# A change to a kernel

A Trainium2 kernel in raw Bass. Each change is traced through the code before it is run; then its result is given, and at the end why.

## The inputs

From the reference program:

~~~python
kernel_name = 'mk_adj_resnorm_d1_adj_512_e4be7f'
_drawn_inputs = setup_inputs
def setup_inputs(seed: int = 0):
    np.random.seed(seed)
    _w = jnp.asarray
    def _rec_inputs():
        import jax
        import jax.numpy as jnp
        _gk = jax.random.key(seed)
        x = 7.22e-05 + 1 * jax.random.normal(jax.random.fold_in(_gk, 1), (16, 1024, 512), jnp.float32)
        _a = jax.random.bernoulli(jax.random.fold_in(_gk, 2), 0.015625, (1024, 1024))
        _a = jnp.logical_or(_a, jnp.swapaxes(_a, -1, -2))
        _a = jnp.logical_or(_a, jnp.eye(1024, dtype=bool))
        _af = _a.astype(jnp.float32)
        adj = _af
        return x, adj
    x, adj = _rec_inputs()
    def _L0_gnn_setup():
        import jax, jax.numpy as jnp
        import numpy as np
        B, N, D = (8, 2048, 512)
        key = jax.random.key(seed)
        k1, k2, k3, k4, k5 = jax.random.split(key, 5)
        neuron_states = jax.random.normal(k1, (B, N, D), dtype=jnp.float32)
        adjacency = jax.random.randint(k2, (N, N), 0, 2).astype(jnp.float32)
        scale = 1.0 / np.sqrt(D)
        Wq = jax.random.normal(k3, (D, D), dtype=jnp.float32) * scale
        Wk = jax.random.normal(k4, (D, D), dtype=jnp.float32) * scale
        Wv = jax.random.normal(k5, (D, D), dtype=jnp.float32) * scale
        return {'neuron_states': neuron_states, 'adjacency': adjacency, 'Wq': Wq, 'Wk': Wk, 'Wv': Wv}
    _L0_gnn_all = _L0_gnn_setup()
    _L0_gnn_in = {k: v for k, v in _L0_gnn_all.items() if k in ('Wq', 'Wk', 'Wv', )}
    del _L0_gnn_all
    return {
        "x": x,
        "adj": adj,
        "L0_gnn_Wq": _L0_gnn_in["Wq"],
        "L0_gnn_Wk": _L0_gnn_in["Wk"],
        "L0_gnn_Wv": _L0_gnn_in["Wv"],
    }
def setup_inputs(seed=0):
    import zlib
    import numpy as np
    out = dict(_drawn_inputs(seed))
    spreads = {}
    factors = {}
    for name, (base, spread) in spreads.items():
        noise = np.random.default_rng([zlib.crc32(name.encode()), seed]).standard_normal(out[name].shape)
        drawn = base * np.exp(spread * noise) if base else spread * noise
        out[name] = jnp.asarray(drawn.astype(out[name].dtype))
    for name, factor in factors.items():
        out[name] = (out[name] * factor).astype(out[name].dtype)
    return out
~~~

## The kernel

This version passes the check below. Parts that the changes do not touch are left out, as marked.

~~~python
from contextlib import ExitStack
import concourse.bass as bass
from concourse import mybir
F32 = mybir.dt.float32
BF16 = mybir.dt.bfloat16
F32R = mybir.dt.float32r
ALU = mybir.AluOpType
ACT = mybir.ActivationFunctionType
AX = mybir.AxisListType
P = 128
BANK = 512
DMA = 16
EPS = 1e-5
X11, X12, X22, S1, S2, S3, S4 = range(7)
B11, B21, B22, T1, T2, T3, T4 = range(7)
LEFT = {1: X11, 2: X12, 3: S4, 4: X22, 5: S1, 6: S2, 7: S3}
RIGHT = {1: B11, 2: B21, 3: B22, 4: T4, 5: T1, 6: T2, 7: T3}
# ... lines 18 to 25 stand in the diff
    MT = N // P
    HALVES = N // BANK
    Q = 32
    HT = MT // 2
    assert D == BANK and HALVES == 2 and KD == 4 and MT == 8
# ... lines 31 to 37 stand in the diff
    CRING = 3
    RRING = 4
    with ExitStack() as ctx:
        def sb(name, shape, dt):
            return ctx.enter_context(nc.sbuf_tensor(name, shape, dt))
        def sem(name):
            return ctx.enter_context(nc.semaphore(name))
        x_hi = sb("x_hi", [P, 7, 2, BANK], F32R)
        x_lo = sb("x_lo", [P, 7, 2, BANK], F32R)
        yv = sb("yv", [P, 14 * 2 * BANK], F32R)
        aw = sb("aw", [P, 14 * BANK], F32R)
        rel = sb("rel", [P, MT, N], F32)
        scr = sb("scr", [P, 6, N], F32)
        squares = sb("squares", [P, SQRING, BANK], F32)
        square_sum = sb("square_sum", [P, HALVES, BANK], F32)
        v_raw = sb("v_raw", [P, 4, BANK], F32)
# ... lines 54 to 63 left out
        banks = ctx.enter_context(nc.psum_tensor("banks", [P, 8, BANK], F32))
        bank = [banks[:, i, :] for i in range(8)]
        wqk_loaded = [sem(f"wqk_loaded{k}") for k in range(KD)]
        wv_loaded = sem("wv_loaded")
        x_loaded = [sem(f"x_loaded{n}") for n in range(2)]
        adj_loaded = [sem(f"adj_loaded{m}") for m in range(MT)]
# ... lines 70 to 76 stand in the diff
        zeros_set = sem("zeros_set")
        w_hi_made = sem("w_hi_made")
# ... lines 79 to 89 stand in the diff
        first_sum = {q: sem(f"first_sum{q}") for q in (S1, S2, S3, S4)}
        y_done = sem("y_done")
        y_p1 = sem("y_p1")
# ... lines 93 to 145 left out
        a_hi = aw[:, 0:7 * BANK].rearrange("p (q d e) -> p q d e", q=7, d=2)
        a_lo = aw[:, 7 * BANK:14 * BANK].rearrange("p (q d e) -> p q d e", q=7, d=2)
        wv_hi, wv_lo = a_hi, a_lo
        adj_slot = {0: 0, 1: 1, 4: 2, 5: 3, 2: 4, 3: 5, 6: 0, 7: 1}
        x_raw = scr[:, 0:4, :]
        def raw_block(n, d):
            return x_raw[:, 2 * d:2 * d + 2, n * BANK:(n + 1) * BANK]
        x21_raw = raw_block(1, 0)
        raw_of = {X11: raw_block(0, 0), X12: raw_block(0, 1), X22: raw_block(1, 1)}
# ... lines 155 to 161 stand in the diff
            return rel[:, i, BANK:N]
        def c21(i):
            return rel[:, HT + i, 0:BANK]
        def c22(i):
            return rel[:, HT + i, BANK:N]
# ... lines 167 to 179 left out
        def v_block(whole, m_half, e_half, i):
            first = HT * m_half + 2 * i
            return whole[:, first:first + 2, e_half * 2 * P:(e_half + 1) * 2 * P]
        V_BLOCKS = ((0, 0), (1, 1), (1, 0), (0, 1))
# ... lines 184 to 191 left out
        square_order = []
        for pair in range(2):
# ... lines 194 to 206 left out
        w_stage = rel[:, :, :].rearrange("p m (a n) -> p (m a) n", n=BANK)
        wq_raw, wk_raw, a_sums = (w_stage[:, KD * i:KD * (i + 1), :] for i in (0, 2, 3))
        def staged(first):
            return yv[:, first * BANK:(first + KD) * BANK].rearrange("p (i n) -> p i n", n=BANK)
        wq_hi, wq_lo, wk_hi, wk_lo = (staged(first) for first in (0, 8, 12, 22))
        wv_raw = res
# ... lines 213 to 227 stand in the diff
        A_BANK = 4
        def a_block(d, e):
            return banks[:, A_BANK + 2 * d:A_BANK + 2 * d + 2, e * 2 * P:(e + 1) * 2 * P]
        def a_sum_block(i):
            return a_sums[:, i, :].rearrange("p (d e) -> p d e", d=2)
# ... lines 233 to 241 stand in the diff
        def cols(i):
            return slice(i * P, (i + 1) * P)
        block = ctx.enter_context(nc.Block())
        @block.sync
# ... lines 246 to 253 stand in the diff
                sp.dma_start(res[:, t % RRING, :], x_v[b, :, t, :]).then_inc(res_loaded[t % RRING], DMA)
# ... lines 255 to 267 stand in the diff
            def wait_stored(b, t):
                sp.wait_ge(out_stored[t % RRING], b * (2 * DMA) + (t // RRING + 1) * DMA)
            def batch(b, first, last):
                sp.wait_ge(x_split, b * 7 + 7)
# ... lines 272 to 289 stand in the diff
                load_adj(7)
                if not last:
                    sp.wait_ge(s_m21, b * HT + HT)
                    sp.wait_ge(s_m22, b * HT + HT)
                    load_x(b + 1)
                    sp.wait_ge(s_m12, b * HT + HT)
# ... lines 296 to 301 stand in the diff
                    if t > 0:
                        wait_stored(b, t - 1)
                        if t - 1 < RRING:
                            load_res(b, t - 1 + RRING)
                        elif not last:
# ... lines 307 to 315 left out
        def _(pe):
# ... lines 317 to 328 left out
            for ks, js in (((0, 1), range(KD)), ((2, 3), (0, 1)), ((2, 3), (2, 3))):
                for k in ks:
                    pe.wait_ge(w_split, 2 * k + 2)
                    for j in js:
# ... lines 333 to 337 left out
                        if k == KD - 1:
                            mm.then_inc(a_done, 1)
            def y_products(b):
                pe.wait_ge(a_loaded, b * DMA + DMA)
# ... lines 342 to 348 stand in the diff
                        if k == 1:
                            pe.wait_ge(o_taken, b * MT + (0 + j + 1))
# ... lines 351 to 367 left out
            def s_products(b, pair):
                for k in S_ROUNDS:
                    left, right = LEFT[k], RIGHT[k]
# ... lines 371 to 398 left out
            def v_products(b):
                pe.wait_ge(w_loaded, b * DMA + DMA)
                for k in V_ROUNDS:
                    left, right = LEFT[k], RIGHT[k]
# ... lines 403 to 447 left out
        def _(act):
            def x_piece(b, q, first=False):
                if q == X22:
                    act.wait_ge(x_loaded[1], b * DMA + DMA)
                elif q in (X11, X12):
                    act.wait_ge(x_loaded[0], b * DMA + DMA)
                elif first:
# ... lines 455 to 461 stand in the diff
                act.activation(wk_hi[:, k, :], wk_raw[:, k, :], ACT.Copy).then_inc(w_hi_made, 1)
            def wv_hi_piece(i):
                q = WV_PIECES[i]
                if q in WV_SUMS:
# ... lines 466 to 488 stand in the diff
                for j in range(2):
                    act.wait_ge(y_done, y_count(b, 1, j))
                    act.activation(y_p1_raw[j], y_bank["a"][j], ACT.Copy).then_inc(y_p1, 1)
            def y_blocks(b, first):
                for j in range(2):
                    act.wait_ge(y_done, y_count(b, 2, j))
# ... lines 495 to 502 stand in the diff
                for j in range(2):
                    act.wait_ge(y_t2, b * 2 + (j + 1))
                    y_hi_piece(b, T2, j, y_t2_raw[j])
                for j in range(2):
                    act.wait_ge(y_c22, b * 2 + (j + 1))
                    y_hi_piece(b, B22, j, y_b22_raw[j])
# ... lines 509 to 521 left out
            def square(b, name, i):
                act.wait_ge(masked_sem[name], b * HT + (i + 1))
                if (name, i) in firsts:
                    act.wait_ge(blocks_turned, b * HALVES + (half_of[name] + 1))
                    target = square_sum[:, half_of[name], :]
                else:
                    n = added_order.index((name, i))
                    act.wait_ge(square_added, b * ADDED + (n + 1))
                    target = squares[:, n % SQRING, :]
                act.activation(target, block_of[name](i), ACT.Square).then_inc(squared, 1)
            def chunk(b, t):
                if t < CRING:
                    act.wait_ge(s_done, b * S_COUNT + S_COUNT)
                    for masked in (s_m11, s_m22, s_m21, s_m12):
                        act.wait_ge(masked, b * HT + HT)
# ... lines 537 to 545 stand in the diff
            def v_copy(b, i):
                act.wait_ge(v_done, v_count(b, 1, i))
                act.activation(v_p1_raw[i], v_bank["a"][i], ACT.Copy).then_inc(v_p1, 1)
            def v_hi_piece(b, block, i):
                if block == (0, 0):
                    act.wait_ge(v_done, v_count(b, 2, i))
                    source = v_bank["a"][i]
                if block == (1, 1):
                    act.wait_ge(v_c22, b * 2 + (i + 1))
                    source = v_c22_raw[i]
                if block == (1, 0):
                    act.wait_ge(v_c21, b * 2 + (i + 1))
                    source = v_p1_raw[i]
                if block == (0, 1):
                    act.wait_ge(v_c12, b * 2 + (i + 1))
                    source = v_u2_raw[i]
                act.activation(v_block(v_hi, *block, i), pair_of(source), ACT.Copy).then_inc(v_hi_made, 1)
            def batch(b, first, last):
                if not first:
                    y_first(b)
                y_blocks(b, first)
                s_copy(b, 0)
                y_t1_block(b, 0)
# ... lines 569 to 578 stand in the diff
                for name, i in square_order[6:SQUARES - 1]:
                    square(b, name, i)
                v_copy(b, 0)
                square(b, *square_order[SQUARES - 1])
                v_copy(b, 1)
                chunk(b, 0)
                v_hi_piece(b, (0, 0), 0)
# ... lines 586 to 593 stand in the diff
                    for q in X_IN_TILE[0]:
                        x_piece(b + 1, q)
                for t in range(MT):
                    if t + CRING < MT:
                        chunk(b, t + CRING)
                    if not last:
# ... lines 600 to 621 stand in the diff
                dve.tensor_tensor(wq_lo[:, k, :], wq_raw[:, k, :], wq_hi[:, k, :].bitcast(F32),
                                  ALU.subtract).then_inc(w_split, 1)
# ... lines 624 to 639 stand in the diff
                    dve.tensor_tensor(a_raw_of[T3], a_block(1, 1), a12_raw, ALU.subtract).then_inc(a_sum, 1)
                if q == T2:
                    dve.wait_ge(a_sum, a_sum_place[T1])
                    dve.tensor_tensor(a_raw_of[T2], a_block(1, 1), a_raw_of[T1], ALU.subtract).then_inc(a_sum, 1)
                if q == T4:
                    dve.wait_ge(a_sum, a_sum_place[T2])
# ... lines 646 to 669 stand in the diff
                                  ALU.subtract).then_inc(y_split[q], 1)
            def y_first(b):
                bb = y_bank["b"]
                for j in range(2):
                    dve.wait_ge(y_p1, b * 2 + (j + 1))
                    dve.wait_ge(y_done, y_count(b, 5, j))
# ... lines 676 to 689 stand in the diff
                    dve.tensor_tensor(y_t2_raw[j], bb[j], y_c11_raw[j], ALU.add).then_inc(y_t2, 1)
                    y_lo_piece(b, T3, j, bb[j])
                for j in range(2):
                    y_lo_piece(b, T2, j, y_t2_raw[j])
                for j in range(2):
                    dve.wait_ge(y_done, y_count(b, 7, j))
                    dve.tensor_tensor(y_b22_raw[j], c[j], y_b22_raw[j], ALU.add).then_inc(y_c22, 1)
                for j in range(2):
                    dve.wait_ge(y_q, b * 2 + (j + 1))
                    dve.wait_ge(y_done, y_count(b, 3, j))
# ... lines 700 to 712 stand in the diff
                for i in tiles:
                    dve.wait_ge(adj_loaded[i], b * DMA + DMA)
                    dve.wait_ge(s_done, s_count(b, 2, i))
                    dve.tensor_tensor(c11(i), a[i % 2], adj_of(i, 0), ALU.mult).then_inc(s_m11, 1)
                for i in tiles:
                    if pair == 0:
                        dve.wait_ge(y_t1, b * 2 + (i + 1))
                        dve.wait_ge(y_split[B22], b * 2 + (i + 1))
                    dve.wait_ge(s_done, s_count(b, 7, i))
                    dve.tensor_tensor(c22(i), c[i % 2], c21(i), ALU.add).then_inc(s_r, 1)
                for i in tiles:
# ... lines 724 to 732 stand in the diff
                    dve.tensor_tensor(c21(i), c21(i), adj_of(HT + i, 0), ALU.mult).then_inc(s_m21, 1)
                for i in tiles:
# ... lines 735 to 740 stand in the diff
            def v_lo_piece(b, block, i, source):
                dve.wait_ge(v_hi_made, b * 8 + (2 * V_BLOCKS.index(block) + i + 1))
                dve.tensor_tensor(v_block(v_lo, *block, i), pair_of(source), v_block(v_hi, *block, i).bitcast(F32),
                                  ALU.subtract).then_inc(v_split, 1)
# ... lines 745 to 777 left out
            def norms(b):
                dve.wait_ge(quads_placed, b * COPIES + COPIES)
                dve.tensor_reduce(norm2[:, :], quad_sums[:, :, :], AX.X, ALU.add).then_inc(norm2_made, 1)
            def output(b, t):
# ... lines 782 to 792 left out
                dve.tensor_scalar(var_eps[:, :], mean_var[:, 1:2], EPS, None, ALU.add).then_inc(var_made, 1)
            def normalise(b, t):
                slot = t % RRING
                dve.wait_ge(rstd_made, b * MT + (t + 1))
                dve.tensor_scalar(res[:, slot, :], res[:, slot, :], mean_var[:, 0:1], rstd[:, 0:1],
                                  ALU.subtract, ALU.mult).then_inc(normed, 1)
            def batch(b, first, last):
# ... lines 800 to 807 stand in the diff
                v_lo_piece(b, (0, 0), 0, v_bank["a"][0])
                v_lo_piece(b, (0, 0), 1, v_bank["a"][1])
# ... lines 810 to 813 left out
                v_sum(b, 5, 0)
                chunk(b, 1)
# ... lines 816 to 826 stand in the diff
                    v_lo_piece(b, (0, 1), i, v_u2_raw[i])
                chunk(b, 2)
                for t in range(MT):
                    if t == 0 and not last:
                        for q in X_IN_TILE[0]:
                            x_piece(b + 1, q)
# ... lines 833 to 835 left out
                    if not last:
                        for q in X_IN_TILE.get(t + 1, ()):
# ... lines 838 to 847 stand in the diff
            batch(B - 1, False, True)
        @block.gpsimd
        def _(pool):
# ... lines 851 to 858 left out
            def x_sum_of(b, q):
                if q == S1:
                    pool.wait_ge(x_split, b * 7 + x_place[X22])
                    pool.tensor_tensor(raw_of[S1], x21_raw, raw_of[X22], ALU.add).then_inc(x_sum, 1)
                if q == S3:
                    pool.wait_ge(x_sum, b * 4 + x_sum_place[S1])
                    pool.wait_ge(x_loaded[0], b * DMA + DMA)
                    pool.tensor_tensor(raw_of[S3], raw_of[X11], x21_raw, ALU.subtract).then_inc(x_sum, 1)
                if q == S2:
# ... lines 868 to 898 stand in the diff
                pool.tensor_tensor(y_t1_raw[j], y_b22_raw[j], y_t2_raw[j], ALU.subtract).then_inc(y_t1, 1)
            def t4_raw(b, j):
                pool.wait_ge(y_c12, b * 2 + (j + 1))
                pool.tensor_tensor(y_t4_raw[j], y_b21_raw[j], y_t2_raw[j], ALU.subtract).then_inc(y_t4, 1)
            def y_lo_piece(b, q, j, source):
                pool.wait_ge(y_hi_made[q], b * 2 + (j + 1))
                pool.tensor_tensor(y_lo[:, q, j, :], source, y_hi[:, q, j, :].bitcast(F32),
                                   ALU.subtract).then_inc(y_split[q], 1)
# ... lines 907 to 926 left out
            def s_blocks(b):
                for name, i in square_order:
                    if name == "m22" and i % 2 == 0:
                        mask22(b, i)
                        mask22(b, i + 1)
                    if (name, i) not in firsts:
                        add_square(b, name, i)
# ... lines 934 to 938 left out
                pool.tensor_tensor(rstd[:, :], var_eps[:, :], minus_half[:, 0:1], ALU.pow).then_inc(rstd_made, 1)
            def batch(b, last):
# ... lines 941 to 947 stand in the diff
                    power_var(b, t)
                    for q in sums.get(t, ()):
# ... lines 950 to 953 left out
def kernel(x, adj, L0_gnn_Wq, L0_gnn_Wk, L0_gnn_Wv):
# ... lines 955 to 970 left out
    w_kept = nc.dram_tensor("w_kept", (P, 14 * BANK), F32).ap()
# ... lines 972 to 975 left out
~~~

## The check

Each version is built for the chip and then run in the instruction-level simulator with its race detector on. The run must end, and the outputs must be finite and agree with the reference within bounds. A version can fail by a data race, a semaphore race, a deadlock, NaN or inf, wrong values, a read of memory that it has not written, or a refusal by the build. The simulator fills memory that was never written with NaN and refuses most reads of bytes that still belong to an earlier tile.

## Change 1, to the kernel above

~~~diff
--- before.py
+++ after.py
@@ -18,8 +18,8 @@
 Y_ROUNDS = (1, 5, 2, 6, 4, 7, 3)
 S_ROUNDS = (1, 6, 2, 7, 5, 4, 3)
 V_ROUNDS = (1, 6, 2, 7, 5, 4, 3)
-X_PIECES = (X22, X11, S1, X12, S3, S2, S4)
-X_SUMS = (S1, S3, S2, S4)
+X_PIECES = (X11, X22, S1, X12, S2, S3, S4)
+X_SUMS = (S1, S2, S3, S4)
 def adjacency_attention_layernorm(nc, x, xT, adj, wq, wk, wvT, a_kept, w_kept, out):
     B, N, D = x.shape
     KD = D // P
@@ -31,7 +31,6 @@
     Y_COUNT = 14
     S_COUNT = 28
     V_COUNT = 14
-    WSLOTS = 4
     IDLE_PRODUCTS = 11
     COPIES = (P // Q) ** 2
     SQRING = 2
@@ -70,7 +69,7 @@
         res_loaded = [sem(f"res_loaded{r}") for r in range(RRING)]
         out_stored = [sem(f"out_stored{r}") for r in range(RRING)]
         a_stored = sem("a_stored")
-        w_stored = [sem(f"w_stored{i}") for i in range(WSLOTS)]
+        w_stored = sem("w_stored")
         a_loaded = sem("a_loaded")
         w_loaded = sem("w_loaded")
         const_set = sem("const_set")
@@ -79,11 +78,12 @@
         w_split = sem("w_split")
         wv_sum = sem("wv_sum")
         wv_hi_made = sem("wv_hi_made")
-        wv_split = sem("wv_split")
         a_done = sem("a_done")
+        a12_copied = sem("a12_copied")
         a_sum = sem("a_sum")
         a_hi_made = sem("a_hi_made")
         a_split = sem("a_split")
+        a_t3_split = sem("a_t3_split")
         x_hi_made = sem("x_hi_made")
         x_split = sem("x_split")
         x_sum = sem("x_sum")
@@ -155,7 +155,9 @@
         raw_of.update({S1: raw_of[X22], S3: x21_raw, S2: raw_of[X22], S4: raw_of[X12]})
         x_place = {q: i + 1 for i, q in enumerate(X_PIECES)}
         x_sum_place = {q: i + 1 for i, q in enumerate(X_SUMS)}
-        X_IN_TILE = {0: (X22, X11), 1: (S1,), 2: (X12,), 3: (S3,), 4: (S2,), 5: (S4,)}
+        X_IN_TILE = {0: (X11, X22), 1: (S1,), 2: (X12,), 3: (S2,), 4: (S3,), 5: (S4,)}
+        first_raw_of = dict(raw_of)
+        first_raw_of.update({S1: rel[:, 2:4, BANK:N], S2: rel[:, HT:HT + 2, 0:BANK]})
         def c11(i):
             return rel[:, i, 0:BANK]
         def c12(i):
@@ -213,15 +215,11 @@
         def wv_block(d, e):
             return wv_raw[:, 2 * d:2 * d + 2, e * 2 * P:(e + 1) * 2 * P]
         def wv_sum_block(i):
-            return scr[:, adj_slot[2], i * BANK:(i + 1) * BANK].rearrange("p (d e) -> p d e", d=2)
+            return v_raw[:, i, :].rearrange("p (d e) -> p d e", d=2)
         wv_raw_of = {B11: wv_block(0, 0), B21: wv_block(1, 0), B22: wv_block(1, 1),
-                     T1: wv_sum_block(0), T2: wv_sum_block(1), T3: wv_block(0, 1), T4: wv_block(1, 0)}
+                     T1: wv_sum_block(0), T2: wv_sum_block(1), T3: wv_sum_block(2), T4: wv_sum_block(3)}
         WV_PIECES = (B11, B21, B22, T1, T3, T2, T4)
         WV_SUMS = (T1, T3, T2, T4)
-        wv_slot = [squares[:, :, :], square_sum[:, :, :], v_raw[:, 0:2, :], v_raw[:, 2:4, :]]
-        w_kept_v = w_kept.rearrange("p (h q n) -> p q h n", h=2, n=BANK)
-        def wv_part(i, h):
-            return wv_slot[i % WSLOTS][:, h, :].rearrange("p (d e) -> p d e", d=2)
         def w_v(w):
             return w.rearrange("(k p) d -> p k d", p=P)
         zeros = w_stage[:, KD, :].bitcast(BF16)
@@ -233,9 +231,9 @@
         a12_raw = wk_raw[:, 1, :].rearrange("p (d e) -> p d e", d=2)
         a_raw_of = {B11: a_block(0, 0), B21: a_block(1, 0), B22: a_block(1, 1),
                     T1: a_sum_block(0), T2: a_sum_block(1), T3: a_sum_block(2), T4: a_sum_block(3)}
-        A_PIECES = (B11, T1, B21, T2, T4, T3, B22)
+        A_PIECES = (B11, T1, B21, T2, T4, B22)
         A_SUMS = (T1, T3, T2, T4)
-        A_HI = (B11, B21, B22, T1, T2, T4, T3)
+        A_HI = (B11, T1, B21, B22, T2, T3, T4)
         a_place = {q: i + 1 for i, q in enumerate(A_PIECES)}
         a_hi_place = {q: i + 1 for i, q in enumerate(A_HI)}
         a_sum_place = {q: i + 1 for i, q in enumerate(A_SUMS)}
@@ -246,8 +244,8 @@
         def _(sp):
             def load_adj(m):
                 sp.dma_start(scr[:, adj_slot[m], :], adj_v[:, m, :]).then_inc(adj_loaded[m], DMA)
-            def load_x(b):
-                for n in (1, 0):
+            def load_x(b, halves=(1, 0)):
+                for n in halves:
                     rows = slice(n * BANK, (n + 1) * BANK)
                     sp.dma_start(x_raw[:, :, rows], xT_v[b, :, :, rows]).then_inc(x_loaded[n], DMA)
             def load_res(b, t):
@@ -255,13 +253,11 @@
             for k in range(KD):
                 sp.dma_start(wq_raw[:, k, :], w_v(wq)[:, k, :]).then_inc(wqk_loaded[k], DMA)
                 sp.dma_start(wk_raw[:, k, :], w_v(wk)[:, k, :]).then_inc(wqk_loaded[k], DMA)
-            load_x(0)
+            load_x(0, (0, 1))
             for h in range(2):
                 sp.dma_start(wv_raw[:, 2 * h:2 * h + 2, :], w_v(wvT)[:, 2 * h:2 * h + 2, :]).then_inc(wv_loaded, DMA)
+            load_adj(2)
             load_adj(3)
-            def store_wv(i):
-                sp.wait_ge(wv_split, i + 1)
-                sp.dma_start(w_kept_v[:, WV_PIECES[i], :, :], wv_slot[i % WSLOTS]).then_inc(w_stored[i % WSLOTS], DMA)
             def store(b, t):
                 sp.wait_ge(normed, b * MT + (t + 1))
                 sp.dma_start(out_v[b, :, t, :], res[:, t % RRING, :]).then_inc(out_stored[t % RRING], DMA)
@@ -272,18 +268,16 @@
                 for m in (0, 1, 4, 5):
                     load_adj(m)
                 if first:
-                    for i in range(7):
-                        store_wv(i)
-                    load_adj(2)
-                    sp.wait_ge(a_split, 7)
+                    sp.wait_ge(a_split, len(A_PIECES))
+                    sp.wait_ge(a_t3_split, 1)
                     sp.dma_start(a_kept, aw[:, :].bitcast(F32)).then_inc(a_stored, DMA)
+                    sp.wait_ge(w_loaded, DMA)
+                    sp.dma_start(w_kept, aw[:, :].bitcast(F32)).then_inc(w_stored, DMA)
                     for t in range(RRING):
                         load_res(0, t)
-                    for i in range(WSLOTS):
-                        sp.wait_ge(w_stored[i], 2 * DMA if i < 3 else DMA)
-                    sp.wait_ge(a_stored, DMA)
-                sp.wait_ge(y_done, b * Y_COUNT + Y_COUNT)
-                sp.dma_start(aw[:, :].bitcast(F32), w_kept).then_inc(w_loaded, DMA)
+                else:
+                    sp.wait_ge(y_done, b * Y_COUNT + Y_COUNT)
+                    sp.dma_start(aw[:, :].bitcast(F32), w_kept).then_inc(w_loaded, DMA)
                 sp.wait_ge(s_m12, b * HT + 1)
                 load_adj(6)
                 sp.wait_ge(s_m12, b * HT + 2)
@@ -296,6 +290,9 @@
                     load_adj(2)
                     load_adj(3)
                     sp.wait_ge(v_done, b * V_COUNT + V_COUNT)
+                    if first:
+                        sp.wait_ge(a_stored, DMA)
+                        sp.wait_ge(w_stored, DMA)
                     sp.dma_start(aw[:, :].bitcast(F32), a_kept).then_inc(a_loaded, DMA)
                 for t in range(MT):
                     store(b, t)
@@ -342,7 +339,10 @@
                 for k in Y_ROUNDS:
                     left, right = LEFT[k], RIGHT[k]
                     pe.wait_ge(x_split, b * 7 + x_place[left])
-                    pe.wait_ge(a_split, a_place[right])
+                    if right == T3:
+                        pe.wait_ge(a_t3_split, 1)
+                    else:
+                        pe.wait_ge(a_split, a_place[right])
                     if k == 6:
                         pe.wait_ge(a_sum, a_sum_place[T3])
                     for j in range(2):
@@ -455,7 +455,8 @@
                     act.wait_ge(first_sum[q], 1)
                 else:
                     act.wait_ge(x_sum, b * 4 + x_sum_place[q])
-                act.activation(x_hi[:, q, :, :], raw_of[q], ACT.Copy).then_inc(x_hi_made, 1)
+                raw = first_raw_of[q] if first else raw_of[q]
+                act.activation(x_hi[:, q, :, :], raw, ACT.Copy).then_inc(x_hi_made, 1)
             for k in range(KD):
                 act.wait_ge(wqk_loaded[k], 2 * DMA)
                 act.activation(wq_hi[:, k, :], wq_raw[:, k, :], ACT.Copy).then_inc(w_hi_made, 1)
@@ -466,23 +467,24 @@
                     act.wait_ge(wv_sum, WV_SUMS.index(q) + 1)
                 else:
                     act.wait_ge(wv_loaded, 2 * DMA)
-                if i >= WSLOTS:
-                    act.wait_ge(w_stored[i - WSLOTS], DMA)
-                act.activation(wv_part(i, 0).bitcast(F32R), wv_raw_of[q], ACT.Copy).then_inc(wv_hi_made, 1)
+                act.wait_ge(a_stored, DMA)
+                act.wait_ge(y_done, Y_COUNT)
+                act.activation(wv_hi[:, q, :, :], wv_raw_of[q], ACT.Copy).then_inc(wv_hi_made, 1)
             def a_hi_piece(q):
                 if q in A_SUMS:
                     act.wait_ge(a_sum, a_sum_place[q])
                 else:
                     act.wait_ge(a_done, 2 if q == B11 else KD)
                 act.activation(a_hi[:, q, :, :], a_raw_of[q], ACT.Copy).then_inc(a_hi_made, 1)
-            for q in (X22, X11, S1):
-                x_piece(0, q, True)
-            act.wait_ge(a_done, 2)
-            act.activation(a12_raw, a_block(0, 1), ACT.Copy)
-            for q in (B11, B21, B22, T1):
+            x_piece(0, X11, True)
+            a_hi_piece(B11)
+            act.activation(a12_raw, a_block(0, 1), ACT.Copy).then_inc(a12_copied, 1)
+            x_piece(0, X22, True)
+            a_hi_piece(T1)
+            x_piece(0, S1, True)
+            x_piece(0, X12, True)
+            for q in (B21, B22):
                 a_hi_piece(q)
-            x_piece(0, X12, True)
-            a_hi_piece(T2)
             def y_hi_piece(b, q, j, source):
                 act.activation(y_hi[:, q, j, :], source, ACT.Copy).then_inc(y_hi_made[q], 1)
             def y_first(b):
@@ -495,8 +497,9 @@
                     act.activation(y_c11_raw[j], y_bank["a"][j], ACT.Copy).then_inc(y_c11, 1)
                     y_hi_piece(b, B11, j, y_bank["a"][j])
                 if first:
-                    for i in range(3, 7):
-                        wv_hi_piece(i)
+                    a_hi_piece(T4)
+                    x_piece(b, S3, True)
+                    x_piece(b, S4, True)
                 for j in range(2):
                     act.wait_ge(y_done, y_count(b, 4, j))
                     y_hi_piece(b, T3, j, y_bank["b"][j])
@@ -537,9 +540,9 @@
                 else:
                     act.wait_ge(o_done, b * MT + (t - CRING + 1))
                 act.activation(chunk_hi[t % CRING], rel[:, :, cols(t)], ACT.Copy).then_inc(chunk_hi_made, 1)
-            def place_quads(b):
+            def place_quads(b, half):
                 act.wait_ge(blocks_summed, b + 1)
-                for to in range(P // Q):
+                for to in (2 * half, 2 * half + 1):
                     for of in range(P // Q):
                         act.activation(quad_sums[Q * to:Q * (to + 1), :, of], block_sums[Q * of:Q * (of + 1), to::P // Q],
                                        ACT.Copy).then_inc(quads_placed, 1)
@@ -569,10 +572,12 @@
                 s_copy(b, 1)
                 y_t1_block(b, 1)
                 y_last_block(b)
+                for name, i in square_order[0:2]:
+                    square(b, name, i)
                 if first:
-                    for i in range(WSLOTS):
-                        act.wait_ge(w_stored[i], 2 * DMA if i < 3 else DMA)
-                for name, i in square_order[0:6]:
+                    for i in range(7):
+                        wv_hi_piece(i)
+                for name, i in square_order[2:6]:
                     square(b, name, i)
                 s_copy(b, 2)
                 s_copy(b, 3)
@@ -586,8 +591,11 @@
                 chunk(b, 1)
                 v_hi_piece(b, (0, 0), 1)
                 chunk(b, 2)
-                place_quads(b)
-                for block in V_BLOCKS[1:]:
+                place_quads(b, 0)
+                for i in range(2):
+                    v_hi_piece(b, (1, 1), i)
+                place_quads(b, 1)
+                for block in V_BLOCKS[2:]:
                     for i in range(2):
                         v_hi_piece(b, block, i)
                 if not last:
@@ -600,22 +608,19 @@
                         for q in X_IN_TILE.get(t + 1, ()):
                             x_piece(b + 1, q)
             y_first(0)
-            x_piece(0, S3, True)
             x_piece(0, S2, True)
-            for q in (T4, T3):
+            for q in (T2, T3):
                 a_hi_piece(q)
-            x_piece(0, S4, True)
-            for i in range(3):
-                wv_hi_piece(i)
             batch(0, True, False)
             with act.Fori(1, B - 1) as b:
                 batch(b, False, False)
             batch(B - 1, False, True)
         @block.vector
         def _(dve):
-            def x_piece(b, q):
+            def x_piece(b, q, first=False):
+                raw = first_raw_of[q] if first else raw_of[q]
                 dve.wait_ge(x_hi_made, b * 7 + x_place[q])
-                dve.tensor_tensor(x_lo[:, q, :, :], raw_of[q], x_hi[:, q, :, :].bitcast(F32),
+                dve.tensor_tensor(x_lo[:, q, :, :], raw, x_hi[:, q, :, :].bitcast(F32),
                                   ALU.subtract).then_inc(x_split, 1)
             for k in range(KD):
                 dve.wait_ge(w_hi_made, 2 * k + 1)
@@ -624,16 +629,9 @@
                 dve.wait_ge(w_hi_made, 2 * k + 2)
                 dve.tensor_tensor(wk_lo[:, k, :], wk_raw[:, k, :], wk_hi[:, k, :].bitcast(F32),
                                   ALU.subtract).then_inc(w_split, 1)
-            def x_first_sum(q):
-                if q == S1:
-                    dve.wait_ge(x_split, x_place[X22])
-                    dve.tensor_tensor(raw_of[S1], x21_raw, raw_of[X22], ALU.add).then_inc(first_sum[S1], 1)
-                if q == S2:
-                    dve.wait_ge(x_split, x_place[S1])
-                    dve.tensor_tensor(raw_of[S2], raw_of[S1], raw_of[X11], ALU.subtract).then_inc(first_sum[S2], 1)
             def a_sum_of(q):
                 if q == T1:
-                    dve.wait_ge(a_hi_made, a_hi_place[B11])
+                    dve.wait_ge(a12_copied, 1)
                     dve.tensor_tensor(a_raw_of[T1], a12_raw, a_block(0, 0), ALU.subtract).then_inc(a_sum, 1)
                 if q == T3:
                     dve.wait_ge(a_hi_made, a_hi_place[B22])
@@ -646,24 +644,42 @@
                     dve.tensor_tensor(a_raw_of[T4], a_raw_of[T2], a_block(1, 0), ALU.subtract).then_inc(a_sum, 1)
             def a_lo_piece(q):
                 dve.wait_ge(a_hi_made, a_hi_place[q])
+                if q == B11:
+                    dve.wait_ge(a12_copied, 1)
+                if q == B21:
+                    dve.wait_ge(a_hi_made, a_hi_place[B22])
                 dve.tensor_tensor(a_lo[:, q, :, :], a_raw_of[q], a_hi[:, q, :, :].bitcast(F32),
                                   ALU.subtract).then_inc(a_split, 1)
-            x_piece(0, X22)
-            x_first_sum(S1)
-            x_piece(0, X11)
-            x_piece(0, S1)
+            x_piece(0, X11, True)
+            a_lo_piece(B11)
             a_sum_of(T1)
-            a_lo_piece(B11)
+            x_piece(0, X22, True)
             a_lo_piece(T1)
+            x_piece(0, S1, True)
+            x_piece(0, X12, True)
+            a_lo_piece(B21)
             a_sum_of(T3)
             a_sum_of(T2)
-            a_lo_piece(B21)
-            x_piece(0, X12)
-            x_first_sum(S2)
+            x_piece(0, S2, True)
             a_lo_piece(T2)
-            x_piece(0, S3)
-            x_piece(0, S2)
-            a_sum_of(T4)
+            def wv_sum_of(q):
+                if q == T1:
+                    dve.wait_ge(wv_loaded, 2 * DMA)
+                    dve.tensor_tensor(wv_raw_of[T1], wv_block(0, 1), wv_block(0, 0), ALU.subtract).then_inc(wv_sum, 1)
+                if q == T3:
+                    dve.tensor_tensor(wv_raw_of[T3], wv_block(1, 1), wv_block(0, 1), ALU.subtract).then_inc(wv_sum, 1)
+                if q == T2:
+                    dve.wait_ge(wv_sum, 1)
+                    dve.tensor_tensor(wv_raw_of[T2], wv_block(1, 1), wv_raw_of[T1], ALU.subtract).then_inc(wv_sum, 1)
+                if q == T4:
+                    dve.wait_ge(wv_sum, 3)
+                    dve.tensor_tensor(wv_raw_of[T4], wv_block(1, 0), wv_raw_of[T2], ALU.subtract).then_inc(wv_sum, 1)
+            def wv_lo_piece(i):
+                q = WV_PIECES[i]
+                dve.wait_ge(wv_hi_made, i + 1)
+                lo = dve.tensor_tensor(wv_lo[:, q, :, :], wv_raw_of[q], wv_hi[:, q, :, :].bitcast(F32), ALU.subtract)
+                if i == 6:
+                    lo.then_inc(w_loaded, DMA)
             def y_lo_piece(b, q, j, source):
                 dve.wait_ge(y_hi_made[q], b * 2 + (j + 1))
                 dve.tensor_tensor(y_lo[:, q, j, :], source, y_hi[:, q, j, :].bitcast(F32),
@@ -676,14 +692,21 @@
                     dve.tensor_tensor(y_b22_raw[j], bb[j], y_p1_raw[j], ALU.add).then_inc(y_w, 1)
             def y_blocks(b, first):
                 a, bb, c = y_bank["a"], y_bank["b"], y_bank["c"]
-                for j in range(2):
-                    y_lo_piece(b, B11, j, a[j])
-                if first:
-                    dve.wait_ge(a_split, 7)
+                if not first:
+                    for j in range(2):
+                        y_lo_piece(b, B11, j, a[j])
                 for j in range(2):
                     dve.wait_ge(y_w, b * 2 + (j + 1))
                     dve.wait_ge(y_done, y_count(b, 6, j))
                     dve.tensor_tensor(y_b21_raw[j], c[j], y_b22_raw[j], ALU.add).then_inc(y_q, 1)
+                if first:
+                    x_piece(b, S3, True)
+                    for j in range(2):
+                        y_lo_piece(b, B11, j, a[j])
+                    x_piece(b, S4, True)
+                    a_lo_piece(B22)
+                    dve.wait_ge(a_split, len(A_PIECES))
+                    dve.wait_ge(a_t3_split, 1)
                 for j in range(2):
                     dve.wait_ge(y_c11, b * 2 + (j + 1))
                     dve.wait_ge(y_hi_made[T3], b * 2 + (j + 1))
@@ -700,13 +723,16 @@
                     dve.tensor_tensor(y_b21_raw[j], a[j], y_b21_raw[j], ALU.add).then_inc(y_c12, 1)
                 for j in range(2):
                     y_lo_piece(b, B21, j, y_b21_raw[j])
-            def s_blocks(b, pair):
+            def s_blocks(b, pair, first):
                 a, bb, c = (s_bank[pair][n] for n in ("a", "b", "c"))
                 tiles = (2 * pair, 2 * pair + 1)
                 for i in tiles:
                     dve.wait_ge(s_p1, b * HT + (i + 1))
                     dve.wait_ge(s_done, s_count(b, 6, i))
                     dve.tensor_tensor(c12(i), c[i % 2], c21(i), ALU.add).then_inc(s_u2, 1)
+                if first and pair == 0:
+                    for q in WV_SUMS:
+                        wv_sum_of(q)
                 if pair == 0:
                     for j in range(2):
                         y_lo_piece(b, B22, j, y_b22_raw[j])
@@ -724,9 +750,15 @@
                     dve.wait_ge(s_r, b * HT + (i + 1))
                     dve.wait_ge(s_done, s_count(b, 5, i))
                     dve.tensor_tensor(c22(i), bb[i % 2], c22(i), ALU.add).then_inc(s_c22, 1)
+                if first and pair == 0:
+                    wv_lo_piece(0)
+                    wv_lo_piece(1)
                 for i in tiles:
                     dve.wait_ge(s_done, s_count(b, 4, i))
                     dve.tensor_tensor(c21(i), c[i % 2], c21(i), ALU.add).then_inc(s_c21, 1)
+                if first and pair == 0:
+                    wv_lo_piece(2)
+                    wv_lo_piece(3)
                 for i in tiles:
                     dve.wait_ge(adj_loaded[HT + i], b * DMA + DMA)
                     dve.wait_ge(s_c21, b * HT + (i + 1))
@@ -735,6 +767,9 @@
                     dve.wait_ge(s_u2, b * HT + (i + 1))
                     dve.wait_ge(s_done, s_count(b, 3, i))
                     dve.tensor_tensor(c12(i), bb[i % 2], c12(i), ALU.add).then_inc(s_c12, 1)
+                if first and pair == 0:
+                    for n in (4, 5, 6):
+                        wv_lo_piece(n)
                 for i in tiles:
                     dve.wait_ge(s_c12, b * HT + (i + 1))
                     dve.tensor_tensor(c12(i), c12(i), adj_of(i, 1), ALU.mult).then_inc(s_m12, 1)
@@ -800,8 +835,8 @@
                 if not first:
                     y_first(b)
                 y_blocks(b, first)
-                s_blocks(b, 0)
-                s_blocks(b, 1)
+                s_blocks(b, 0, first)
+                s_blocks(b, 1, first)
                 v_sum(b, 6, 0)
                 v_sum(b, 6, 1)
                 chunk(b, 0)
@@ -816,11 +851,11 @@
                 v_sum(b, 5, 1)
                 for i in range(2):
                     v_lo_piece(b, (1, 1), i, v_c22_raw[i])
-                norms(b)
                 for i in range(2):
                     v_sum(b, 4, i)
                 for i in range(2):
                     v_lo_piece(b, (1, 0), i, v_p1_raw[i])
+                norms(b)
                 for i in range(2):
                     v_sum(b, 3, i)
                 for i in range(2):
@@ -838,10 +873,8 @@
                             x_piece(b + 1, q)
                     normalise(b, t)
             y_first(0)
-            for q in (T4, T3):
-                a_lo_piece(q)
-            a_lo_piece(B22)
-            x_piece(0, S4)
+            a_sum_of(T4)
+            a_lo_piece(T4)
             batch(0, True, False)
             with dve.Fori(1, B - 1) as b:
                 batch(b, False, False)
@@ -868,31 +901,22 @@
                     pool.wait_ge(x_split, b * 7 + x_place[S1])
                     pool.tensor_tensor(raw_of[S2], raw_of[S1], raw_of[X11], ALU.subtract).then_inc(x_sum, 1)
                 if q == S4:
+                    pool.wait_ge(x_sum, b * 4 + x_sum_place[S2])
                     pool.wait_ge(x_split, b * 7 + x_place[X12])
-                    pool.wait_ge(x_sum, b * 4 + x_sum_place[S2])
                     pool.tensor_tensor(raw_of[S4], raw_of[X12], raw_of[S2], ALU.subtract).then_inc(x_sum, 1)
+            pool.wait_ge(x_loaded[1], DMA)
+            pool.tensor_tensor(first_raw_of[S1], x21_raw, raw_of[X22], ALU.add).then_inc(first_sum[S1], 1)
             pool.wait_ge(first_sum[S1], 1)
-            pool.wait_ge(x_loaded[0], DMA)
-            pool.wait_ge(a_split, 1)
+            pool.wait_ge(x_split, x_place[S1])
+            pool.tensor_tensor(first_raw_of[S2], first_raw_of[S1], raw_of[X11],
+                               ALU.subtract).then_inc(first_sum[S2], 1)
+            pool.wait_ge(a_hi_made, a_hi_place[T3])
+            pool.tensor_tensor(a_lo[:, T3, :, :], a_raw_of[T3], a_hi[:, T3, :, :].bitcast(F32),
+                               ALU.subtract).then_inc(a_t3_split, 1)
+            pool.wait_ge(x_split, x_place[S2])
             pool.tensor_tensor(raw_of[S3], raw_of[X11], x21_raw, ALU.subtract).then_inc(first_sum[S3], 1)
             pool.wait_ge(first_sum[S2], 1)
-            pool.wait_ge(x_split, x_place[X12])
-            pool.tensor_tensor(raw_of[S4], raw_of[X12], raw_of[S2], ALU.subtract).then_inc(first_sum[S4], 1)
-            def wv_lo_piece(i):
-                pool.wait_ge(wv_hi_made, i + 1)
-                pool.tensor_tensor(wv_part(i, 1).bitcast(F32R), wv_raw_of[WV_PIECES[i]], wv_part(i, 0),
-                                   ALU.subtract).then_inc(wv_split, 1)
-            for i in range(3):
-                wv_lo_piece(i)
-            pool.tensor_tensor(wv_raw_of[T1], wv_block(0, 1), wv_block(0, 0), ALU.subtract).then_inc(wv_sum, 1)
-            pool.wait_ge(wv_sum, 1)
-            pool.tensor_tensor(wv_raw_of[T3], wv_block(1, 1), wv_block(0, 1), ALU.subtract).then_inc(wv_sum, 1)
-            pool.tensor_tensor(wv_raw_of[T2], wv_block(1, 1), wv_raw_of[T1], ALU.subtract).then_inc(wv_sum, 1)
-            pool.wait_ge(wv_sum, 3)
-            pool.wait_ge(wv_split, 2)
-            pool.tensor_tensor(wv_raw_of[T4], wv_block(1, 0), wv_raw_of[T2], ALU.subtract).then_inc(wv_sum, 1)
-            for i in range(3, 7):
-                wv_lo_piece(i)
+            pool.tensor_tensor(raw_of[S4], raw_of[X12], first_raw_of[S2], ALU.subtract).then_inc(first_sum[S4], 1)
             def t1_raw(b, j):
                 pool.wait_ge(y_t2, b * 2 + (j + 1))
                 pool.wait_ge(y_c22, b * 2 + (j + 1))
@@ -941,7 +965,7 @@
                 y_blocks(b)
                 s_blocks(b)
                 power_norm(b)
-                sums = {} if last else {-1: (S1,), 0: (S3,), 1: (S2,), 2: (S4,)}
+                sums = {} if last else {-1: (S1,), 0: (S2,), 1: (S3,), 2: (S4,)}
                 for q in sums.get(-1, ()):
                     x_sum_of(b + 1, q)
                 for t in range(MT):
~~~

### Trace

1. The hunks, in order.
- X_PIECES becomes (X11, X22, S1, X12, S2, S3, S4), X_SUMS (S1, S2, S3, S4).
- WSLOTS and wv_split go; w_stored becomes one semaphore; a12_copied and a_t3_split appear.
- X_IN_TILE follows the new order. first_raw_of places S1 at rel[:, 2:4, 512:1024] and S2 at rel[:, 4:6, 0:512].
- wv_sum_block moves to v_raw rows 0..3; the wv slots go.
- A_PIECES drops T3 (6 entries); A_HI is reordered.
- SP: load_x(0, (0, 1)), early load_adj(2), the a_kept store, a w_kept store after w_loaded, and new waits before the a_kept reload.
- PE waits a_t3_split for T3.
- ACT: the wv high pieces go into aw; new start order; place_quads in halves.
- DVE: takes the wv sums and wv low pieces; new start order; norms moves later.
- Pool: makes the first sums S1, S2, S3, S4 and the T3 low piece.

2. x order, first batch. ACT: X11, B11, a12, X22, T1, S1, X12, B21, B22, then y_first(0), S2, T2, T3, then in y_blocks T4, S3, S4. The x order X11, X22, S1, X12, S2, S3, S4 equals X_PIECES. DVE x_piece order is X11, X22, S1, X12, S2, S3, S4: equal. The ACT high order for a is B11, T1, B21, B22, T2, T3, T4, equal to A_HI. The DVE a_lo order is B11, T1, B21, T2, T4, B22, equal to A_PIECES. Counts agree.

3. Does first_raw_of overlap something live in rel? w_stage rows are half rows: row 2m+a is rel[:, m, a*512:]. wq_raw is rows 0..3 (rel m 0,1), wk_raw rows 8..11 (m 4,5), a_sums rows 12..15 (m 6,7), zeros row 4 (rel[:, 2, 0:512]). S1 takes rows 5 and 7, used by none of these. S2 takes rel[:, 4:6, 0:512], rows 8 and 10: wk_raw[0] and wk_raw[2]. a12_raw is wk_raw[:, 1], row 9, so it is safe. Are wk_raw[0] and [2] dead when Pool writes S2? Pool waits x_split >= x_place[S1] = 3; DVE raises that after its w_split loop, and DVE's w_lo reads precede on the same engine. The wk_hi ACT reads are behind w_hi_made, on which DVE waited. That closes.

4. Later users of those rows: y raws and s copies may write rel. S1 at rel[:, 2:4, 512:] is c12 for i 2,3; c12 is written by DVE in s_blocks pair 1, far behind. S2 at rel[:, 4:6, 0:512] is c21(0), c21(1), written by s_copy on ACT. The S4 sum on Pool reads first_raw_of[S2]; ACT x_piece(S4) waits first_sum[S4], and s_copy follows it on ACT. DVE's S2 low piece is before the y blocks that s products need. Where the y raw buffers lie is in left-out lines; they cannot be judged.

5. Pool start. S1 sum: x21_raw and X22 both lie in half 1, and x_loaded[1] is waited. S2 sum: reads first S1, waited on through first_sum[S1], and X11, in half 0. x_split >= 3 includes X11's piece, made after x_loaded[0]; covered. S3 writes x21_raw in place: its old reader is the S1 sum, on Pool itself, closed by first_sum[S1]. It waits x_split >= 5. S4 writes raw_of[X12] after x_split 5 >= 4, with X12's low piece done. The DVE S3 and S4 pieces wait x_hi_made 6 and 7.

6. Deadlock question over the start. ACT B11 needs a_done 2, from PE, which needs w_split. ACT T1 needs a_sum 1: DVE makes it after X11 and B11's low, needing a_hi_made 1 and a12_copied, both earlier on ACT. ACT S1 needs Pool's first_sum, needing loads only. DVE S1, X12, B21 (waits B22's high, place 4), T3 sum, T2 sum, then S2 piece. ACT reaches B22 after a_done 4. Then ACT y_first(0) waits y_done for product round 5 (y_count(b, 1, j) is round 1, place 1).
PE round 1 needs X11 and B11 only. Round 5: S1 and T1. ACT's y_first therefore proceeds; DVE y_first(0) waits y_done round 5 after S2's piece and T2's low.

7. DVE before y_first needs x_piece S2 (x_hi_made 5) and T2's low (a_hi_made 5). ACT gives these after y_first(0), which waits round 1 only. Pool's S2 sum needs x_split 3. No cycle. PE round 2 needs X12, B21; round 6 needs S2 and T2 (a_place 4) and a_sum of T3, place 2; done by DVE. Then DVE y_first(0), a_sum T4, a_lo T4; ACT T4's high is in y_blocks after y_done round 2 and y_hi B11. PE round 2 needs x_split 4 and a_split 3, both earlier. Does round 2 need a bank that DVE must free? Banks a, b, c with rounds 1(a),5(b),2(a),6(c),4(b),7(c),3(a) fit y_p1 and y_w; the PE wait lines are left out. DVE a_lo T4 waits only for ACT after round 2, and y_first(0) came before on DVE. Good.

8. DVE y_blocks first: round 6 of y, then S3 piece (ACT x_piece S3 after T4; Pool S3 sum after x_split 5 and a_hi T3). a_hi T3 is place 6; ACT T3 needs a_sum 2. Fine. The Pool T3 low needs it too. B11 low needs ACT y_hi B11. S4 follows. a_lo B22 waits a_hi_place 4, old. PE round 4 needs X22 and T4 (a_split 5); 7 needs S3, T3: a_t3_split. Round 3 needs S4, B22 (6). ACT then waits round 4. No cycle; DVE's wait on a_split 6 follows its own increments, and a_t3_split is Pool's.

9. PSUM conflicts. a blocks sit in banks 4..7: a_block(0, e) in 4,5, a_block(1, e) in 6,7. DVE's T1 and B11 low read banks 4,5, and ACT's a12 copy does too; a12_copied orders them. ACT B21 and B22 read 6,7; DVE B21 low waits B22's high; T3, T2, T4 sums read 6,7 on DVE only. B22's low is late in y_blocks, with a_block(1,1) still in banks 6,7. Do Y products use those? The y banks are left out; DVE's `a_split` 7 wait before y_c11 suggests bank release through `y_split`-like waits. Previously DVE's B22 low came before batch; now it follows y_q and precedes the first S products. ACT's B11 high versus PE into banks 4..7 depends on unseen lines; PE round 1 follows a_done products, and a_split >= 1 alone gates round 1. Y banks a, b, c need six banks: 0..3 plus two others, if j is a bank each.

10. Follow that. Six 512-column accumulators in eight banks overlap 4..7 in at least two banks unless banks are shared over time. `pe.wait_ge(o_taken, ...)` for k == 1 is printed; lines for others are left out. If c took 4,5, round 6's writes follow a_split 4 (T2) and a_sum 2, after B11, T1 and a12 reads; the retained `if k == 6: a_sum T3` fits such a release. Banks 4,5 are then free: the readers of 4,5 are B11 high, a12, T1 sum, B11 low, all before. Banks 6,7 hold B21/B22 until B22's low, and round 3, on B22's a_split, comes last. That is consistent.

11. wv: ACT wv_hi_piece writes aw after a_stored and y_done 14, so A is no longer read by PE or SP; the store waited on a_split 6 and a_t3_split. DVE sums write v_raw; no earlier user there. res holds wv until the B pieces are read; load_res(0) on SP waits w_loaded, then w_kept's store is issued. w_loaded's increment is on piece 6 only; earlier DVE pieces complete in order ahead of it. Does `lo.then_inc(w_loaded, DMA)` by a compute engine hold? 16 is one increment; later w_loaded DMAs bring 32 at b=1: b*16+16. Values agree. DVE to PE wait: V products wait 16.

12. Deadlock there: ACT wv pieces follow squares 0 and 1, needing m11 of pair 0. square(…,0:2) needs masked_sem and blocks_turned, or square_added. DVE m11 for tiles 0,1 precedes wv_lo_piece(0). If square_order[0:2] were not m11, the wait could need m22 or m21. DVE blocks at wv_lo_piece(0) before m21 and m12, after s_c22; mask22 is on Pool after s_c22. So m11 or m22 of pair 0 both are reachable. ACT s_copy(2), (3) come later and PE pair 1 waits; DVE's pair 0 needs round 4 and 3, PE in order. PE's pair-0 rounds need no ACT after y_last_block. wv T sums precede. Closed.

13. y_done 14 is reached before S. SP order: a_stored happens after x_split 7 and adjacency loads; w_loaded wait blocks SP before load_adj(6), which needs m12 anyway. adj 0, 1, 4, 5 are already issued; m21 pair 0 uses 4,5. load_adj(0) writes scr slots 0..3, x_raw; x_split 7 covers DVE's readers; Pool's S4 sum precedes. Slot 4 (adj 2) no longer holds wv sums. RAW of wv_sum T3: DVE T4 waits 3. wv_lo T2 reads after wv_hi.

14. v_raw rows used later by v_copy, after V products that need w_loaded; safe. The a_kept reload waits both stores; the b=1 w_kept read follows w_stored, waited in batch 0 on SP.

15. place_quads split: half 0 before (1,1) v pieces, half 1 after; DVE norms moved after (1,0) low pieces. DVE (1,0) low waits v_hi_made for (1,0), ACT after half 1, needing blocks_summed; Pool's later power_norm waits norm. No ring: ACT (1,0) needs v_c21, from DVE v_sum 4, before norms. ACT's chunk 3 follows. Output needs norms, still ahead of it.

16. In the loop: x sums S1, S2, S3, S4. S2 overwrites raw S1 after x_split S1; X11 is read. S3 writes x21 after the x_sum S1 wait. S4 waits S2's sum and X12's piece. x_piece S2 on DVE at tile 3 and Pool S2 at tile 0 need x_split 3 at DVE tile 0 (t+1=1). S3 in tile 4, S4 in 5. The write of raw S4 over X12 follows X12's piece. No cycle appears.

17. Weighing: every printed order closes. The riskiest new access is the S2 sum over wk_raw, closed by `pool.wait_ge(x_split, x_place[S1])`; what remains is the unseen y bank map and the left-out y buffers. The forecast is that the version passes.

Verdict before the run: it passes the check (chance of passing: 70 in 100).

### Result

The version passed the check. It also gave the right result on a Trainium2 chip.

## Why change 1 passed

A near version failed with a data race:

~~~text
RaceCondition: Single-core race (core 0)
WRITE(scr) without proper synchronization with prior op WRITE(scr) which is Pool instruction #16, but this WRITE is only synchronized with Pool instructions through #12. The current op is SDMA packets on HWDGE queue of SP (qSPDynamicHW) engines 0,1,2,3,4,5,6,7,8,9,10,11,12,13,14,15 (#17 on engine 0).
Prior Instruction I-3000 :  PL TensorTensor out=[dt.float32@scr_set+4096:[[6144, 128], [1, 512]]] in=[dt.float32@res_set+256:[[2048, 128], [512, 2], [1, 256]], dt.float32@res_set:[[2048, 128], [512, 2], [1, 256]]] op=AluOpType.subtract  update:S[wv_sum]++1
[cut]
~~~

From that version to this one (the hunks that bear on the fault; 12 others are left out):

~~~diff
--- before.py
+++ after.py
@@ -218,13 +216,9 @@
             return wv_raw[:, 2 * d:2 * d + 2, e * 2 * P:(e + 1) * 2 * P]
         def wv_sum_block(i):
-            return scr[:, adj_slot[2], i * BANK:(i + 1) * BANK].rearrange("p (d e) -> p d e", d=2)
+            return v_raw[:, i, :].rearrange("p (d e) -> p d e", d=2)
         wv_raw_of = {B11: wv_block(0, 0), B21: wv_block(1, 0), B22: wv_block(1, 1),
-                     T1: wv_sum_block(0), T2: wv_sum_block(1), T3: wv_block(0, 1), T4: wv_block(1, 0)}
+                     T1: wv_sum_block(0), T2: wv_sum_block(1), T3: wv_sum_block(2), T4: wv_sum_block(3)}
         WV_PIECES = (B11, B21, B22, T1, T3, T2, T4)
         WV_SUMS = (T1, T3, T2, T4)
-        wv_slot = [squares[:, :, :], square_sum[:, :, :], v_raw[:, 0:2, :], v_raw[:, 2:4, :]]
-        w_kept_v = w_kept.rearrange("p (h q n) -> p q h n", h=2, n=BANK)
-        def wv_part(i, h):
-            return wv_slot[i % WSLOTS][:, h, :].rearrange("p (d e) -> p d e", d=2)
         def w_v(w):
             return w.rearrange("(k p) d -> p k d", p=P)
@@ -263,8 +257,6 @@
             for h in range(2):
                 sp.dma_start(wv_raw[:, 2 * h:2 * h + 2, :], w_v(wvT)[:, 2 * h:2 * h + 2, :]).then_inc(wv_loaded, DMA)
+            load_adj(2)
             load_adj(3)
-            def store_wv(i):
-                sp.wait_ge(wv_split, i + 1)
-                sp.dma_start(w_kept_v[:, WV_PIECES[i], :, :], wv_slot[i % WSLOTS]).then_inc(w_stored[i % WSLOTS], DMA)
             def store(b, t):
                 sp.wait_ge(normed, b * MT + (t + 1))
@@ -277,17 +269,14 @@
                     load_adj(m)
                 if first:
-                    load_adj(2)
-                    for i in range(7):
-                        store_wv(i)
                     sp.wait_ge(a_split, len(A_PIECES))
                     sp.wait_ge(a_t3_split, 1)
                     sp.dma_start(a_kept, aw[:, :].bitcast(F32)).then_inc(a_stored, DMA)
+                    sp.wait_ge(w_loaded, DMA)
+                    sp.dma_start(w_kept, aw[:, :].bitcast(F32)).then_inc(w_stored, DMA)
                     for t in range(RRING):
                         load_res(0, t)
-                    for i in range(WSLOTS):
-                        sp.wait_ge(w_stored[i], 2 * DMA if i < 3 else DMA)
-                    sp.wait_ge(a_stored, DMA)
-                sp.wait_ge(y_done, b * Y_COUNT + Y_COUNT)
-                sp.dma_start(aw[:, :].bitcast(F32), w_kept).then_inc(w_loaded, DMA)
+                else:
+                    sp.wait_ge(y_done, b * Y_COUNT + Y_COUNT)
+                    sp.dma_start(aw[:, :].bitcast(F32), w_kept).then_inc(w_loaded, DMA)
                 sp.wait_ge(s_m12, b * HT + 1)
                 load_adj(6)
@@ -723,4 +731,7 @@
                     dve.wait_ge(s_done, s_count(b, 6, i))
                     dve.tensor_tensor(c12(i), c[i % 2], c21(i), ALU.add).then_inc(s_u2, 1)
+                if first and pair == 0:
+                    for q in WV_SUMS:
+                        wv_sum_of(q)
                 if pair == 0:
                     for j in range(2):
@@ -898,20 +918,4 @@
             pool.wait_ge(first_sum[S2], 1)
             pool.tensor_tensor(raw_of[S4], raw_of[X12], first_raw_of[S2], ALU.subtract).then_inc(first_sum[S4], 1)
-            pool.wait_ge(x_split, 7)
-            def wv_lo_piece(i):
-                pool.wait_ge(wv_hi_made, i + 1)
-                pool.tensor_tensor(wv_part(i, 1).bitcast(F32R), wv_raw_of[WV_PIECES[i]], wv_part(i, 0),
-                                   ALU.subtract).then_inc(wv_split, 1)
-            for i in range(3):
-                wv_lo_piece(i)
-            pool.tensor_tensor(wv_raw_of[T1], wv_block(0, 1), wv_block(0, 0), ALU.subtract).then_inc(wv_sum, 1)
-            pool.wait_ge(wv_sum, 1)
-            pool.tensor_tensor(wv_raw_of[T3], wv_block(1, 1), wv_block(0, 1), ALU.subtract).then_inc(wv_sum, 1)
-            pool.tensor_tensor(wv_raw_of[T2], wv_block(1, 1), wv_raw_of[T1], ALU.subtract).then_inc(wv_sum, 1)
-            pool.wait_ge(wv_sum, 3)
-            pool.wait_ge(wv_split, 2)
-            pool.tensor_tensor(wv_raw_of[T4], wv_block(1, 0), wv_raw_of[T2], ALU.subtract).then_inc(wv_sum, 1)
-            for i in range(3, 7):
-                wv_lo_piece(i)
             def t1_raw(b, j):
                 pool.wait_ge(y_t2, b * 2 + (j + 1))
~~~

The easiest place to break is `scr` slot 4: `adj_slot` gives `load_adj(2)` that slot, and the old `wv_sum_block` put two of the four weight sums, T1 and T2, in it. The message names Pool I-3000 writing `scr_set+4096`. With rows of 1024 elements that is slot 4, and its inputs match `wv_block(0, 1)` minus `wv_block(0, 0)`, the T1 sum. The later write is an SP DMA, ordered only behind Pool #12, not #16; by `adj_slot` and `x_raw`, the only SP DMA that writes slot 4 is `load_adj(2)`.

In the kernel before the change, SP ran `store_wv` for all seven pieces before `load_adj(2)`. The waits `sp.wait_ge(wv_split, i + 1)` reached 7 and covered every Pool sum and its readers. The near version called `load_adj(2)` before that loop, so nothing on SP waited for the sums.

This version issues `load_adj(2)` earlier still, yet the sums are gone from `scr`: `return v_raw[:, i, :].rearrange(...)`. All four sums now sit in `v_raw`, made on DVE, and no printed line writes slot 4 before the early load. Slots 0 to 3 hold `x_raw`, so the inputs do not meet it.

The deciding rule comes from code and message: a DMA write needs a wait covering another engine's earlier accesses to those bytes.

The trace in hindsight. The forecast was right. Step 13 decided it in one clause, "Slot 4 (adj 2) no longer holds wv sums"; step 17 instead ranked the S2 sum over `wk_raw` as riskiest. False: step 13, "load_adj(0) writes scr slots 0..3": it writes slot 0; adjacency tiles 0, 1, 4 and 5 together fill 0 to 3. Step 16, "x_piece S2 on DVE at tile 3" and "S3 in tile 4, S4 in 5": with `X_IN_TILE.get(t + 1, ())` these run at t = 2, 3 and 4. Step 6, "ACT y_first(0) waits y_done for product round 5": the printed wait is `y_count(b, 1, j)`, round 1, as step 7 says. Step 6, "PE round 1 needs X11 and B11 only", and step 9, "a_split >= 1 alone gates round 1": the printed PE lines also wait on `a_loaded` and `o_taken`, and what raises those two before batch 0 is in left-out lines. Step 9 speaks of an `a_split` 7 wait; in this version it is `len(A_PIECES)`, which is 6. Step 13, "RAW of wv_sum T3: DVE T4 waits 3": T4 reads the T2 sum, the third in `WV_SUMS`, not T3. The bank map in steps 9 and 10, the contents of `square_order` and `mask22` in step 12, and the `v_copy` buffers in step 14 rest on left-out lines. The pass settles those doubts for this run.

To carry over. When a load into a shared buffer is issued earlier, list the waits it stood behind and check that each earlier user of that slot either moved to another buffer or is still waited for.
